# A change to a kernel

A Trainium2 kernel in raw Bass. Each change is traced through the code before it is run; then its result is given, and at the end why.

## The inputs

From the reference program:

~~~python
kernel_name = 'mk_recurrent_d2_jaxref_r8_05c400'
~~~

The reference program's inputs, by name, type and shape:

~~~text
L0_attn_X: float32 [4, 1024, 128]
L0_attn_W_qkv: float32 [128, 3072]
L0_attn_W_out: float32 [1024, 128]
L0_ffn_router_w: float32 [8, 128]
L0_ffn_w_fc: float32 [8, 512, 128]
L0_ffn_w_proj: float32 [8, 128, 512]
L0_ffn_shared_fc: float32 [512, 128]
L0_ffn_shared_proj: float32 [128, 512]
L1_attn_dt: float32 [64]
L1_attn_A: float32 [64]
L1_attn_Bmat: float32 [128, 64]
L1_attn_C: float32 [64, 128]
L1_attn_D: float32 [128]
L1_attn_norm_w: float32 [128]
L1_ffn_w_gate: float32 [352, 128]
L1_ffn_w_up: float32 [352, 128]
L1_ffn_w_down: float32 [128, 352]
~~~

## The kernel

This version passes the check below. Parts that the changes do not touch are left out, as marked.

~~~python
import concourse.bass as bass
from concourse import mybir
from contextlib import ExitStack
F32 = mybir.dt.float32
F32R = mybir.dt.float32r
U32 = mybir.dt.uint32
ALU = mybir.AluOpType
ACT = mybir.ActivationFunctionType
AX = mybir.AxisListType
B, T, D = 4, 1024, 128
NT = B * T
P = 128
TILES = NT // P
TPB = T // P
CH = 512
NCH = NT // CH
H, DH = 16, 64
PAIRS = H // 2
NM = 8
K2R = DH + NM
NPR = 8
ADD0 = 8
E, FF = 8, 512
ROUTED = -(-(2 * NT // CH + E - 1) // 4) * 4
FT = FF // P
S = 64
INNER = 352
IB = [(0, 128), (128, 128), (256, 96)]
BLK = 16
LN_EPS = 1e-5
RMS_EPS = 1e-6
# ... lines 32 to 48 left out
def rest_of_w_qkv(nc, g, src):
    nc.gpsimd.tensor_tensor(g.w_lo[:, :, :].rearrange("p c d -> p (c d)"), src,
                            g.w_hi[:, :, :].rearrange("p c d -> p (c d)").bitcast(F32), ALU.subtract).then_inc(g.wlo_staged, 1)
def layer0_norm_and_router(nc, ctx, g):
# ... lines 53 to 72 left out
    before = sb("before", [P, P], F32)
# ... lines 74 to 113 left out
    def tiles(b):
        return slice(b * TPB, (b + 1) * TPB)
    def cols(b):
        return slice(b * T, (b + 1) * T)
    with nc.Block() as block:
# ... lines 119 to 121 left out
                sp.dma_start(x_tok[:, tiles(b), :], g.inp["X"][b].rearrange("(n p) d -> p n d", p=P)).then_inc(x_in[b], 16)
# ... lines 123 to 161 left out
        def _(act):
            for b in range(B):
                act.wait_ge(xt_ready, b + 1)
                nc.scalar.activation(g.xh[:, cols(b)], ps_t[b % 2][:, :], ACT.Copy).then_inc(hi_done, 1)
            act.wait_ge(g.attn_w_in, 48)
            nc.scalar.activation(g.wo[0][:, :], g.wout[:, 0, :], ACT.Copy)
            nc.scalar.activation(g.wo[1][:, :], g.wout[:, 1, :], ACT.Copy)
            nc.scalar.activation(g.w_hi[:, :, :], g.qkv[:, 0, :, :], ACT.Copy).then_inc(g.w_staged, 1)
            act.wait_ge(gap_done, B)
            nc.scalar.activation(ratio[:, :], gap[:, :], ACT.Exp).then_inc(ratio_done, 1)
        @block.vector
        def _(v):
            n = 0
            def step(ins):
                nonlocal n
                n += 1
                ins.then_inc(route, 1)
                v.wait_ge(route, n)
            def moments(b):
                v.wait_ge(x_in[b], 16)
                for t in range(TPB):
                    ins = nc.vector.bn_stats(stats[:, b % 2, t, :], x_tok[:, b * TPB + t, :])
                ins.then_inc(stats_done, 1)
                v.wait_ge(stats_done, 2 * b + 1)
                for t in range(TPB):
                    ins = nc.vector.bn_aggr(mv[:, b, t, :], stats[:, b % 2, t, :])
                ins.then_inc(stats_done, 1)
                v.wait_ge(stats_done, 2 * b + 2)
                nc.vector.tensor_scalar(var_eps[:, b, :], mv[:, b, :, 1], LN_EPS, None, ALU.add).then_inc(var_done, 1)
            def normalise(b):
                v.wait_ge(rstd_done, b + 1)
                for t in range(TPB):
                    x = x_tok[:, b * TPB + t, :]
                    ins = nc.vector.tensor_scalar(x, x, mv[:, b, t, 0:1], rstd[:, b, t:t + 1], ALU.subtract, ALU.mult)
                ins.then_inc(xn_done, 1)
            def low(b):
                v.wait_ge(hi_done, b + 1)
                nc.vector.tensor_tensor(g.xl[:, cols(b)], ps_t[b % 2][:, :], g.xh[:, cols(b)].bitcast(F32), ALU.subtract).then_inc(lo_done, 1)
            def two_largest(b):
# ... lines 201 to 206 left out
                for t in range(b * TPB, (b + 1) * TPB):
                    ins = nc.vector.max(top[:, t, :], logits[:, t, :])
                step(ins)
                nc.vector.tensor_tensor(gap[:, r], top[:, r, 1], top[:, r, 0], ALU.subtract).then_inc(gap_done, 1)
# ... lines 211 to 259 left out
            for k in range(2):
                ins = nc.vector.tensor_reduce(pos_f[:, k, :], mine[k][:, :, :], AX.X, ALU.add)
            step(ins)
            step(nc.vector.tensor_copy(g.pos[:, :, :], pos_f[:, :, :]))
            step(nc.vector.tensor_tensor(past[:, :, :], tile_no[:, :].unsqueeze(2).to_broadcast([P, ROUTED, E]),
                                         ends[:, :].unsqueeze(1).to_broadcast([P, ROUTED, E]), ALU.is_ge))
            step(nc.vector.tensor_reduce(owner[:, :], past[:, :, :], AX.X, ALU.add))
            step(nc.vector.tensor_scalar(owner[:, :], owner[:, :], float(E - 1), float(P), ALU.min, ALU.mult))
            step(nc.vector.tensor_scalar(g.tile_w[:, :], owner[:, :], row_no[:, 0:1], None, ALU.add))
        @block.tensor
        def _(pe):
            def transposed(b):
                pe.wait_ge(xn_done, b + 1)
                if b >= 2:
                    pe.wait_ge(lo_done, b - 1)
                for t in range(TPB):
                    ins = nc.tensor.transpose(ps_t[b % 2][:, t * P:(t + 1) * P], x_tok[:, b * TPB + t, :], g.ident[:, :])
                ins.then_inc(xt_ready, 1)
            def router(b):
                pe.wait_ge(lo_done, b + 1)
                if b >= 2:
                    pe.wait_ge(lg_done, b - 1)
                for t in range(TPB):
                    tok = slice(b * T + t * P, b * T + (t + 1) * P)
                    out = ps_lg[b % 2][:, t * E:(t + 1) * E]
                    nc.tensor.matmul(out, g.xh[:, tok], rw_hi[:, :], start=True, stop=False)
                    nc.tensor.matmul(out, g.xh[:, tok], rw_lo[:, :], start=False, stop=False)
                    ins = nc.tensor.matmul(out, g.xl[:, tok], rw_hi[:, :], start=False, stop=True)
                ins.then_inc(lg_ready, 1)
# ... lines 289 to 303 left out
def expert_tiles(nc, ctx, g, routed):
    sb, pb, sem = g.scope(ctx)
    tag = "r_" if routed else "s_"
    NTI = ROUTED if routed else NCH
    NS = 4
    NI = NTI // NS
    NB = NS * FT
    LAST = NI - 1
    LAG = 5
    NZ = 4
    NH = 8
    NO = 2
    NW = 2 if routed else 1
    NX = 2
# ... lines 318 to 364 left out
    def is_int(i, value):
        return isinstance(i, int) and i == value
    def near(i, k, n):
        if k < 0:
            return None if is_int(i, 0) else (i - 1, k + n)
        if k >= n:
            return None if is_int(i, LAST) else (i + 1, k - n)
        return i, k
    def tile(i, s):
        return near(i, s, NS)
    def blk(i, q):
        return near(i, q, NB)
    def turns(eng, body):
        body(0)
        if LAST > 1:
            with eng.Fori(1, LAST) as i:
                body(i)
        body(LAST)
    with nc.Block() as block:
        @block.sync
        def _(sp):
            if not routed:
                sp.dma_start(w_raw[0][:, :], g.inp["shared_d"]).then_inc(w_in[0], 16)
                return
            def load(i, s):
                sp.dma_start(x_raw[s][:, :, :], g.rows[bass.ds((i * NS + s) * CH, CH), :].rearrange("(n p) d -> p n d", p=P)).then_inc(x_in[s], 16)
            for s in range(NS):
                load(0, s)
            with sp.Fori(1, NI) as i:
                for s in range(NS):
                    sp.wait_ge(xt_ready, (i - 1) * NS + s + 1)
                    load(i, s)
        @block.tensor
        def _(pe):
            def tokens(i, s):
                pe.wait_ge(x_in[s], i * 16 + 16)
                if not (is_int(i, 0) and s == 0):
                    pe.wait_ge(xlo_done, i * NS + s)
                for t in range(CH // P):
                    ins = nc.tensor.transpose(ps_x[:, t * P:(t + 1) * P], x_raw[s][:, t, :], g.ident[:, :])
                ins.then_inc(xt_ready, 1)
            def up(i, q):
                s, j = divmod(q, FT)
                if j == 0:
                    if routed:
                        pe.wait_ge(xlo_done, i * NS + s + 1)
                        pe.wait_ge(uplo_done, i * NS + s + 1)
                    elif is_int(i, 0) and s == 0:
                        pe.wait_ge(uplo_done, 1)
                pe.wait_ge(relu_done, i * NB + q + 1)
# ... lines 415 to 425 left out
            def down(i, q):
                s, j = divmod(q, FT)
                if j == 0:
                    if routed:
                        pe.wait_ge(dnlo_done, i * NS + s + 1)
                    elif is_int(i, 0) and s == 0:
                        pe.wait_ge(dnlo_done, 1)
                    pe.wait_ge(o_done, i * NS + s + 1)
# ... lines 434 to 440 left out
            def token_rows(i, s):
                pe.wait_ge(o_done, NO + i * NS + s + 1)
                pe.wait_ge(y_done, i * NS + s + 1)
                for t in range(CH // P):
                    ins = nc.tensor.transpose(ps_y[:, t * P:(t + 1) * P], oT[s % NO][:, t * P:(t + 1) * P], g.ident[:, :])
                ins.then_inc(y_ready, 1)
            def body(i):
                for q in range(NB):
                    s, j = divmod(q, FT)
                    up(i, q)
                    if routed and j == 0 and tile(i, s + 1):
                        tokens(*tile(i, s + 1))
                    if routed and j == 2 and tile(i, s - 2):
                        token_rows(*tile(i, s - 2))
                    if blk(i, q - LAG):
                        down(*blk(i, q - LAG))
# ... lines 457 to 475 left out
        def _(act):
            def weights(i, s, part):
                cols = slice(part * FF, (part + 1) * FF)
                if part == 0:
                    act.wait_ge(w_in[s], i * 16 + 16)
                elif not (is_int(i, 0) and s < NW):
                    act.wait_ge(down_done, NH + (i * NS + s - NW + 1) * FT)
                nc.scalar.activation(w_hi[s % NW][:, cols], w_raw[s][:, cols], ACT.Copy).then_inc((uphi_done, dnhi_done)[part], 1)
            def tokens(i, s):
                act.wait_ge(xt_ready, i * NS + s + 1)
                nc.scalar.activation(x_hi[s % NX][:, :], ps_x, ACT.Copy).then_inc(xhi_done, 1)
            def relu(i, q):
                act.wait_ge(z_ready, i * NB + q + 1)
                act.wait_ge(sq_done, i * NB + q + 1)
                nc.scalar.activation(r[:, q % NZ, :], ps_z[q % NZ][:, :], ACT.Relu).then_inc(relu_done, 1)
            def high(i, q):
                act.wait_ge(sq_done, NZ + i * NB + q + 1)
                act.wait_ge(down_done, i * NB + q + 1)
                nc.scalar.activation(h_hi[:, q % NH, :], r2[:, q % NH, :], ACT.Copy).then_inc(hi_done, 1)
            def result(i, s):
                act.wait_ge(down_done, NH + (i * NS + s + 1) * FT)
                if routed:
                    act.wait_ge(y_ready, i * NS + s + 1)
                    dst = oT[s % NO][:, :]
                else:
                    dst = oT_all[:, bass.ds((i * NS + s) * CH, CH)]
                nc.scalar.activation(dst, ps_o[s % NO][:, :], ACT.Copy).then_inc(o_done, 1)
            def store(i, s):
                act.wait_ge(y_done, i * NS + s + 2)
                act.dma_start(g.results[bass.ds((i * NS + s) * CH, CH), :].rearrange("(n p) d -> p n d", p=P), y_row[s][:, :, :]).then_inc(y_out[s], 16)
            def body(i):
                for q in range(NB):
                    s, j = divmod(q, FT)
                    relu(i, q)
                    if blk(i, q - 2):
                        high(*blk(i, q - 2))
                    if routed and j == 0 and tile(i, s + 1):
                        tokens(*tile(i, s + 1))
                        weights(*tile(i, s + 1), 0)
                    if routed and j == 1:
                        if not (is_int(i, 0) and s == 0):
                            weights(i, s, 1)
                        if tile(i, s - 3):
                            store(*tile(i, s - 3))
                    if j == 1 and tile(i, s - 2):
                        result(*tile(i, s - 2))
            act.sem_inc(relu_done, NZ)
# ... lines 523 to 544 left out
        def _(pool):
# ... lines 546 to 552 left out
            def weight_rows(i, s):
                if not is_int(i, 0):
                    pool.wait_ge(dnlo_done, (i - 1) * NS + s + 1)
                nc.gpsimd.tensor_copy(w_row[s][:, :], g.tile_w[:, bass.ds(i * NS + s, 1)]).then_inc(row_done, 1)
            def weights(s):
                nc.gpsimd.indirect_dma_start(w_raw[s][:, :], None, g.inp["experts_d"],
                                             bass.IndirectOffsetOnAxis(ap=w_row[s][:, 0:1], axis=0)).then_inc(w_in[s], 16)
            def body(i):
                for q in range(NB):
                    s, j = divmod(q, FT)
                    ahead = tile(i, s + NS - 1)
                    if j == 2 and ahead:
                        pool.wait_ge(row_done, ahead[0] * NS + ahead[1] + 1)
                    pool.wait_ge(relu_done, NZ + i * NB + q + 1)
                    pool.wait_ge(lo_done, i * NB + q + 1)
                    nc.gpsimd.tensor_tensor(r2[:, q % NH, :], r[:, q % NZ, :], r[:, q % NZ, :], ALU.mult).then_inc(sq_done, 1)
                    if j == 1 and ahead:
                        weight_rows(*ahead)
                    if j == 2 and ahead:
                        weights(ahead[1])
            pool.sem_inc(sq_done, NZ)
# ... lines 574 to 580 left out
        def _(v):
            def rest(i, s, part):
                cols = slice(part * FF, (part + 1) * FF)
                v.wait_ge((uphi_done, dnhi_done)[part], i * NS + s + 1)
                nc.vector.tensor_tensor(w_lo[s % NW][:, cols], w_raw[s][:, cols], w_hi[s % NW][:, cols].bitcast(F32),
                                        ALU.subtract).then_inc((uplo_done, dnlo_done)[part], 1)
            def tokens(i, s):
                v.wait_ge(xhi_done, i * NS + s + 1)
                nc.vector.tensor_tensor(x_lo[s % NX][:, :], ps_x, x_hi[s % NX][:, :].bitcast(F32), ALU.subtract).then_inc(xlo_done, 1)
            def square(i, q):
                v.wait_ge(relu_done, NZ + i * NB + q + 1)
                v.wait_ge(lo_done, i * NB + q + 1)
                nc.vector.tensor_tensor(r2[:, q % NH, :], r[:, q % NZ, :], r[:, q % NZ, :], ALU.mult).then_inc(sq_done, 1)
            def low(i, q):
                v.wait_ge(hi_done, i * NB + q + 1)
                nc.vector.tensor_tensor(h_lo[:, q % NH, :], r2[:, q % NH, :], h_hi[:, q % NH, :].bitcast(F32), ALU.subtract).then_inc(lo_done, 1)
            def token_rows(i, s):
                v.wait_ge(y_ready, NO + i * NS + s + 1)
                if not is_int(i, 0):
                    v.wait_ge(y_out[s], i * 16)
                nc.vector.tensor_copy(y_row[s][:, :, :].rearrange("p t d -> p (t d)"), ps_y).then_inc(y_done, 1)
            def body(i):
                for q in range(NB):
# ... lines 604 to 608 left out
                    if not routed:
                        continue
                    if j == 0 and tile(i, s + 1):
                        tokens(*tile(i, s + 1))
                        rest(*tile(i, s + 1), 0)
                    if j == 1 and not (is_int(i, 0) and s == 0):
                        rest(i, s, 1)
                    if j == 3 and tile(i, s - 2):
                        token_rows(*tile(i, s - 2))
            v.sem_inc(lo_done, NH)
# ... lines 619 to 643 left out
def layer0_attention(nc, ctx, g):
    sb, pb, sem = g.scope(ctx)
    N = B * PAIRS
    KT = T // P
    STEPS = 2 * KT
    CK = 2 * STEPS
    SCALE = DH ** -0.5
    HALVES = 16
    PER_STEP = HALVES // KT
    EARLY = 2
    COPIED = 4 * 16
    PARTS = 4
    ADDS = 2 * (KT - 1)
    qkv, wout, w_hi, w_lo, wo = g.qkv, g.wout, g.w_hi, g.w_lo, g.wo
    K2, probs, psum_k, mask, ones = g.K2, g.probs, g.psum_k, g.mask, g.ones
    w_in, preset, w_staged, wlo_staged, add_done = g.attn_w_in, g.preset, g.w_staged, g.wlo_staged, g.add_done
    Q1 = [[sb(f"Q1_{p}{x}", [P, T], F32R) for x in range(2)] for p in range(2)]
    Q2 = [[sb(f"Q2_{p}{x}", [K2R, T], F32R) for x in range(2)] for p in range(2)]
    K1 = [[sb(f"K1_{p}{x}", [P, T], F32R) for x in range(2)] for p in range(2)]
    vT = sb("vT", [P, T], F32)
    V = [sb(f"V{p}", [P, KT, 2 * DH], F32) for p in range(2)]
    rden = sb("rden", [P, CH], F32)
    attn = sb("attn", [P, CH], F32)
    mxh = sb("mxh", [P, NM, 2], F32)
    mx = sb("mx", [P, NM], F32)
    warm = sb("warm", [P, 1], F32)
    x_rows = sb("x_rows", [P, D], F32)
    at_rows = sb("at_rows", [P, 2, 1], U32)
    ps_s = [pb(f"ps_s{i}", [P, CH]) for i in range(2)]
    ps_m = [pb(f"ps_m{i}", [P, CH]) for i in range(2)]
    ps_v = [pb(f"ps_v{i}", [P, CH]) for i in range(2)]
    ps_x = [pb(f"ps_x{i}", [P, CH]) for i in range(2)]
    s_ready = sem("s_ready")
    p_done = sem("p_done")
    pv_done = sem("pv_done")
    m_ready = sem("m_ready")
    m_done = sem("m_done")
    mx_done = sem("mx_done")
    q2_done = sem("q2_done")
    x_ready = sem("x_ready")
    hi_done = sem("qk_hi_done")
    k_copied = sem("k_copied")
    q_copied = sem("q_copied")
    xa_done = sem("xa_done")
    xv_done = sem("xv_done")
    picked = sem("picked")
    scattered = sem("scattered")
    attn_done = sem("attn_done")
    LIST = [("K0", 0, "v"), ("K1", 1, "v"), ("den1", 2, "v"), ("Q0", 3, "v"), ("max1", 6, "v"), ("out1", 7, "v"),
            ("Q1", 8, "v"), ("V0", 9, "a"), ("den0", 10, "v"), ("V1", 11, "a"), ("VT0", 13, "a"), ("max0", 14, "v"),
            ("out0", 14, "v"), ("VT1", 15, "a")]
    FIRST = ["K0", "K1", "Q0", "Q1", "V0", "V1", "VT0", "max0", "VT1"]
    DVE_AT = {1: ["K0"], 2: ["K1"], 3: ["rec1 0", "rec1 1"], 4: ["Q0"], 5: ["rec1 2", "rec1 3"], 6: ["attn1"],
              7: ["max1"], 8: ["out1"], 9: ["Q1"], 11: ["rec0 0", "rec0 1"], 12: ["rec0 2", "rec0 3"], 13: ["attn0"],
              15: ["max0", "out0"]}
    LAST = ["den1", "out1"]
    PLACE = {name: i for i, (name, _, _) in enumerate(LIST)}
    STEP = {t: [name for name, step, _ in LIST if step == t] for t in range(STEPS)}
    READER = {name: r for name, _, r in LIST}
    PER = {c: sum(r == c for r in READER.values()) for c in "av"}
    AHEAD = {c: sum(READER[n] == c for n in FIRST) for c in "av"}
    READ = {"a": xa_done, "v": xv_done}
    def nth(n, name):
        if n is N:
            return N * len(LIST) + len(FIRST) + LAST.index(name) + 1
        return FIRST.index(name) + 1 if n is None else n * len(LIST) + len(FIRST) + PLACE[name] + 1
    def reads(n, name):
        c = READER[name]
        if n is None:
            return sum(READER[k] == c for k in FIRST[:FIRST.index(name) + 1])
        if n is N:
            return N * PER[c] + AHEAD[c] + LAST.index(name) + 1
        return n * PER[c] + AHEAD[c] + sum(r == c for _, _, r in LIST[:PLACE[name] + 1])
    def rounded(n, name):
        names = FIRST if n is None else [k for k, _, _ in LIST]
        upto = sum(k[0] in "KQ" for k in names[:names.index(name) + 1])
        return upto if n is None else n * 4 + 4 + upto
    def bank(n, name):
        u = FIRST.index(name) + 1 if n is None else len(FIRST) + 1 + PLACE[name]
        return ps_x[u % 2]
    def added(t):
        hf, kt = divmod(t, KT)
        return hf * ADDS + 2 * max(kt, 1)
    def half_rows(t):
        unit, at = divmod(t + KT + EARLY, KT)
        return unit, range(at * PER_STEP, (at + 1) * PER_STEP)
    def pairs(eng):
        with eng.Fori(0, N // 2) as i:
            for par in range(2):
                yield i * 2 + par, par
    with nc.Block() as block:
        @block.sync
        def _(sp):
            def copies(n, par):
                for name in ("K0", "K1", "Q0", "Q1"):
                    sp.wait_ge(hi_done, rounded(n, name))
                    cols = slice(int(name[1]) * CH, (int(name[1]) + 1) * CH)
                    for x in range(2):
                        if name[0] == "K":
                            sp.dma_start(K1[par][x][DH:P, cols].bitcast(F32), K1[par][x][0:DH, cols].bitcast(F32)).then_inc(k_copied, 16)
                        else:
                            sp.dma_start(Q2[par][x][0:DH, cols].bitcast(F32), Q1[par][x][0:DH, cols].bitcast(F32)).then_inc(q_copied, 16)
            copies(None, 0)
            for n, par in pairs(sp):
                copies(n, 1 - par)
            sp.wait_ge(k_copied, COPIED * (N + 1))
            sp.wait_ge(q_copied, COPIED * (N + 1))
        @block.tensor
        def _(pe):
            def other(n, par, name, b):
                o = bank(n, name)
                if n is None:
                    i = FIRST.index(name)
                    if i >= 2:
                        pe.wait_ge(READ[READER[FIRST[i - 2]]], reads(n, FIRST[i - 2]))
                elif n is N:
                    pe.wait_ge(xa_done, N * PER["a"] + AHEAD["a"])
                    pe.wait_ge(xv_done, N * PER["v"] + AHEAD["v"])
                elif PLACE[name] >= 2:
                    before = LIST[PLACE[name] - 2][0]
                    pe.wait_ge(READ[READER[before]], reads(n, before))
                elif name == "K0":
                    pe.wait_ge(xv_done, n * PER["v"] + AHEAD["v"])
                else:
                    pe.wait_ge(xa_done, n * PER["a"] + AHEAD["a"])
                if name[0] in "KQ" or name in ("V0", "V1"):
                    c = "QKV".index(name[0])
                    tok = bass.ds(b * T + int(name[1]) * CH, CH)
                    if name == "K0":
                        pe.wait_ge(w_staged, 1 if n is None else n + 2)
                        pe.wait_ge(wlo_staged, 1 if n is None else n + 2)
                    nc.tensor.matmul(o[:, :], w_hi[:, c, :], g.xh[:, tok], start=True, stop=False)
                    nc.tensor.matmul(o[:, :], w_hi[:, c, :], g.xl[:, tok], start=False, stop=False)
                    ins = nc.tensor.matmul(o[:, :], w_lo[:, c, :], g.xh[:, tok], start=False, stop=True)
                elif name in ("VT0", "VT1"):
                    pe.wait_ge(xa_done, reads(n, "V" + name[2]))
                    for t in range(CH // P):
                        col = int(name[2]) * CH + t * P
                        ins = nc.tensor.transpose(o[:, t * P:(t + 1) * P], vT[:, col:col + P], g.ident[:, :])
                elif name in ("max0", "max1"):
                    unit = 0 if n is None else n * 2 + (1 if name == "max1" else 2)
                    pe.wait_ge(mx_done, unit + 1)
                    ins = nc.tensor.matmul(o[DH:K2R, 0:P], mx[:, :], g.ident[:, :], start=True, stop=True)
                elif name in ("den0", "den1"):
                    hf = int(name[3])
                    pe.wait_ge(add_done, ADD0 + n * 2 * ADDS + (0 if hf else ADDS))
                    for x in range(2):
                        rows = slice(x * DH, (x + 1) * DH)
                        ins = nc.tensor.matmul(o[rows, :], ones[:, :], psum_k[hf][x][:, :], start=True, stop=True)
                else:
                    hf = int(name[3])
                    pe.wait_ge(attn_done, n * 2 + (1 if hf else 2))
                    ins = nc.tensor.matmul(o[:, :], wo[1 - par if hf else par][:, :], attn[:, :], start=True, stop=True)
                ins.then_inc(x_ready, 1)
            def half_row(unit, i, par, hf):
                x, t, kh = i // 8, i // 2 % 4, i % 2
                if not (isinstance(unit, int) and unit * HALVES + i < 2):
                    pe.wait_ge(m_done, unit * HALVES + i - 1)
                q = hf * CH + t * P
                nc.tensor.matmul(ps_m[i % 2][:, :], Q1[par][x][:, q:q + P], K1[par][x][:, kh * CH:(kh + 1) * CH],
                                 start=True, stop=True).then_inc(m_ready, 1)
            def values(n, par, t):
                hf, kt = divmod(t, KT)
                for x in range(2):
                    k = 2 * t + x
                    pe.wait_ge(p_done, n * CK + k + 1)
                    rows = slice(x * DH, (x + 1) * DH)
                    nc.tensor.matmul(ps_v[hf][rows, :], V[par][:, kt, rows], probs[:, k % NPR, :],
                                     start=kt == 0, stop=kt == KT - 1).then_inc(pv_done, 1)
            pe.wait_ge(preset, 3)
            for name in FIRST:
                if name == "max0":
                    pe.wait_ge(xv_done, reads(None, "Q1"))
                    pe.wait_ge(k_copied, COPIED)
                    for i in range(HALVES):
                        half_row(0, i, 0, 0)
                other(None, 0, name, 0)
            for i in range(EARLY * PER_STEP):
                half_row(1, i, 0, 1)
            for x in range(2):
                nc.tensor.matmul(ps_v[1][x * DH:(x + 1) * DH, :], ones[:, :], probs[:, x, :], start=True, stop=True)
            for n, par in pairs(pe):
                b = (n + 1) // PAIRS % B
                for t in range(STEPS):
                    hf, kt = divmod(t, KT)
                    keys, qs = slice(kt * P, (kt + 1) * P), slice(hf * CH, (hf + 1) * CH)
                    if t == 0:
                        pe.wait_ge(q_copied, COPIED * (n + 1))
                    if kt == 0:
                        pe.wait_ge(q2_done, n * 4 + 2 * hf + 2)
                    if t == KT - EARLY:
                        pe.wait_ge(xv_done, reads(n, "Q0"))
                        pe.wait_ge(k_copied, COPIED * (n + 2))
                    if t == STEPS - EARLY:
                        pe.wait_ge(xv_done, reads(n, "Q1"))
                    unit, halves = half_rows(t)
                    for x in range(2):
                        if t:
                            pe.wait_ge(p_done, n * CK + 2 * t + x - 1)
                        nc.tensor.matmul(ps_s[x][:, :], K1[par][x][:, keys], Q1[par][x][:, qs], start=True, stop=False)
                        nc.tensor.matmul(ps_s[x][:, :], K2[par][x][:, keys], Q2[par][x][:, qs],
                                         start=False, stop=True).then_inc(s_ready, 1)
                        half_row(n * 2 + unit, halves[x], par if unit == 1 else 1 - par, unit % 2)
                    for name in STEP[t]:
                        other(n, par, name, b)
                    if t >= 3 and t % 2:
                        values(n, par, t - 3)
                        values(n, par, t - 2)
                values(n, par, STEPS - 2)
                values(n, par, STEPS - 1)
            for name in LAST:
                other(N, 0, name, 0)
        @block.scalar
        def _(act):
            def stage(n, par):
                nc.scalar.activation(wo[1 - par][:, :], wout[:, bass.ds((n + 1) % PAIRS, 1), :].rearrange("p a d -> p (a d)"), ACT.Copy)
                nc.scalar.activation(w_hi[:, :, :].rearrange("p c d -> p (c d)"),
                                     qkv[:, bass.ds((n + 2) % PAIRS, 1), :, :].rearrange("p a c d -> p (a c d)"),
                                     ACT.Copy).then_inc(w_staged, 1)
            def read(n, name, par):
                if READER[name] == "v" and name[0] not in "KQ":
                    return
                o = bank(n, name)
                act.wait_ge(x_ready, nth(n, name))
                if name[0] in "KQ":
                    cols = slice(int(name[1]) * CH, (int(name[1]) + 1) * CH)
                    for x in range(2):
                        rows = o[x * DH:(x + 1) * DH, :]
                        ins = nc.scalar.activation((K1 if name[0] == "K" else Q1)[par][x][0:DH, cols], rows, ACT.Copy)
                    ins.then_inc(hi_done, 1)
                elif name in ("V0", "V1"):
                    cols = slice(int(name[1]) * CH, (int(name[1]) + 1) * CH)
                    nc.scalar.activation(vT[:, cols], o[:, :], ACT.Copy).then_inc(xa_done, 1)
                elif name in ("VT0", "VT1"):
                    half = int(name[2])
                    tiles = V[par][:, 4 * half:4 * half + 4, :].rearrange("p t d -> p (t d)")
                    nc.scalar.activation(tiles, o[:, :], ACT.Copy).then_inc(xa_done, 1)
            act.wait_ge(preset, 3)
            nc.scalar.activation(warm[:, :], ones[:, 0:1], ACT.Exp)
            for name in FIRST:
                read(None, name, 0)
                if name == "V1":
                    nc.scalar.activation(w_hi[:, :, :], qkv[:, 1, :, :], ACT.Copy).then_inc(w_staged, 1)
            for n, par in pairs(act):
# ... lines 888 to 906 left out
            def pick(n):
                nc.gpsimd.tensor_copy(x_rows[:, :], g.x_tok[:, bass.ds(n * D, D)]).then_inc(picked, 1)
                nc.gpsimd.tensor_copy(at_rows[:, :, :], g.pos[:, :, bass.ds(n, 1)]).then_inc(picked, 1)
            def scatter(k):
                nc.gpsimd.indirect_dma_start(g.rows[:, :], bass.IndirectOffsetOnAxis(ap=at_rows[:, k, 0:1], axis=0),
                                             x_rows[:, :], None).then_inc(scattered, 16)
            pick(0)
            for n, par in pairs(pool):
                for t in range(STEPS):
                    hf, kt = divmod(t, KT)
                    if t == 1:
                        pool.wait_ge(picked, n * 2 + 2)
                    if kt == 1:
                        pool.wait_ge(x_ready, nth(n, "den1") if hf else nth(n, "den0") - len(LIST))
                    if kt:
                        for x in range(2):
                            k = 2 * t + x
                            pool.wait_ge(p_done, n * CK + k + 1)
                            if kt > 1:
                                pool.wait_ge(add_done, ADD0 + n * 2 * ADDS + hf * ADDS + 2 * (kt - 2) + x + 1)
                            acc = psum_k[hf][x][:, :]
                            nc.gpsimd.tensor_tensor(acc, probs[:, (k - 2) % NPR, :] if kt == 1 else acc,
                                                    probs[:, k % NPR, :], ALU.add).then_inc(add_done, 1)
                    if kt == 1:
                        scatter(hf)
                    if t == 12:
                        pool.wait_ge(w_staged, n + 3)
                        rest_of_w_qkv(nc, g, qkv[:, bass.ds((n + 2) % PAIRS, 1), :, :].rearrange("p a c d -> p (a c d)"))
                pool.wait_ge(scattered, (n + 1) * 2 * 16)
                pick((n + 1) % TILES)
            pool.wait_ge(scattered, 2 * TILES * 16)
        @block.vector
        def _(v):
            def half_max(unit, i):
                v.wait_ge(m_ready, unit * HALVES + i + 1)
                if i == 0 and not (isinstance(unit, int) and unit == 0):
                    v.wait_ge(mx_done, unit)
                nc.vector.tensor_reduce(mxh[:, i // 2, i % 2:i % 2 + 1], ps_m[i % 2][:, :], AX.X, ALU.max).then_inc(m_done, 1)
                if i == HALVES - 1:
                    v.wait_ge(m_done, unit * HALVES + HALVES)
                    nc.vector.tensor_reduce(mx[:, :], mxh[:, :, :], AX.X, ALU.max).then_inc(mx_done, 1)
            def inverse(n, hf, part):
                name = f"den{hf}"
                cols = slice(part * P, (part + 1) * P)
                v.wait_ge(x_ready, nth(n, name))
                ins = nc.vector.reciprocal(rden[:, cols], bank(n, name)[:, cols])
                if part == PARTS - 1:
                    ins.then_inc(xv_done, 1)
            def normalise(n, hf):
                v.wait_ge(xv_done, reads(n, f"den{hf}"))
                if hf == 0:
                    v.wait_ge(pv_done, n * CK + CK // 2)
                nc.vector.tensor_tensor(attn[:, :], ps_v[hf][:, :], rden[:, :], ALU.mult).then_inc(attn_done, 1)
            def read(n, name, par):
                if READER[name] != "v":
                    return
                o = bank(n, name)
                if name[0] in "KQ":
                    v.wait_ge(hi_done, rounded(n, name))
                    cols = slice(int(name[1]) * CH, (int(name[1]) + 1) * CH)
                    for x in range(2):
                        hi = K1 if name[0] == "K" else Q1
                        low = K2[par][x][0:DH, cols] if name[0] == "K" else Q1[par][x][DH:P, cols]
                        ins = nc.vector.tensor_tensor(low, o[x * DH:(x + 1) * DH, :], hi[par][x][0:DH, cols].bitcast(F32), ALU.subtract)
                    ins.then_inc(xv_done, 1)
                elif name[:3] == "max":
                    hf = int(name[3])
                    v.wait_ge(x_ready, nth(n, name))
                    for x in range(2):
                        ins = nc.vector.tensor_tensor(
                            Q2[1 - par if hf else par][x][DH:K2R, hf * CH:(hf + 1) * CH].rearrange("p (j q) -> p j q", j=4),
                            o[DH:K2R, 0:P].unsqueeze(1).to_broadcast([NM, 4, P]),
                            mask[DH:K2R, x, :].rearrange("p (j q) -> p j q", j=4), ALU.mult)
                        ins.then_inc(q2_done, 1)
                    v.wait_ge(q2_done, 2 if n is None else n * 4 + (4 if hf else 6))
                    v.sem_inc(xv_done, 1)
                else:
                    unit = n * 2 + (B * PAIRS * 2 - 1 if name == "out1" else 0)
                    v.wait_ge(x_ready, nth(n, name))
                    pair = unit // 2 % N
                    tok = bass.ds(pair // PAIRS * T + int(name[3]) * CH, CH)
                    nc.vector.tensor_tensor(g.sT[:, tok], o[:, :], g.sT[:, tok], ALU.add).then_inc(xv_done, 1)
            v.wait_ge(w_in, 48)
            for name in FIRST:
                if name == "max0":
                    for i in range(HALVES):
                        half_max(0, i)
                read(None, name, 0)
            for i in range(EARLY * PER_STEP):
                half_max(1, i)
            for n, par in pairs(v):
                for t in range(STEPS):
                    for what in DVE_AT.get(t, []):
                        if what[:3] == "rec":
                            inverse(n, int(what[3]), int(what[5]))
                        elif what[:4] == "attn":
                            normalise(n, int(what[4]))
                        else:
                            read(n, what, 1 - par)
                    unit, halves = half_rows(t)
                    for i in halves:
                        half_max(n * 2 + unit, i)
            for part in range(PARTS):
                inverse(N, 1, part)
            normalise(N, 1)
            read(N, "out1", 0)
QS = 7
MAGIC = 1.5 * 2.0 ** 22
def quantise(nc, v, q_step, base, streams):
    n = len(streams)
    for k in range(QS):
        for i, (x, s, rs, val, m) in enumerate(streams):
            p, nb, _ = x.shape
            wide = [p, nb, BLK]
            if k:
                v.wait_ge(q_step, base + (k - 1) * n + i + 1)
            if k == 0:
                ins = nc.vector.tensor_reduce(s, x, AX.X, ALU.max, apply_absolute_value=True)
            elif k == 1:
                ins = nc.vector.tensor_scalar(s, s, 1.0 / 6.0, 1e-12, ALU.mult, ALU.max)
            elif k == 2:
                ins = nc.vector.reciprocal(rs, s)
            elif k == 3:
                ins = nc.vector.scalar_tensor_tensor(val, x, 1.0 - 2.0 ** -23, rs.unsqueeze(2).to_broadcast(wide), ALU.mult, ALU.mult)
            elif k == 4:
                ins = nc.vector.tensor_scalar(m.bitcast(U32), val.bitcast(U32), 0x7F800000, None, ALU.bitwise_and)
            elif k == 5:
                ins = nc.vector.tensor_scalar(m, m, 1.0, MAGIC, ALU.max, ALU.mult)
            else:
                ins = nc.vector.tensor_tensor(val, val, m, ALU.add)
            ins.then_inc(q_step, 1)
def layer1(nc, ctx, g):
    sb, pb, sem = g.scope(ctx)
    TC = CH // P
    NBX = TC * D // BLK
    NBI = INNER // BLK
    HT = TC // 2
    HALF = T // CH
    LAST = NCH - 1
# ... lines 1046 to 1074 left out
    def scratch(name, nb):
        return (sb(name + "_s", [P, nb], F32), sb(name + "_rs", [P, nb], F32),
                sb(name + "_val", [P, nb, BLK], F32), sb(name + "_m", [P, nb, BLK], F32))
# ... lines 1078 to 1142 left out
    def rows(b):
        return slice(b * TPB, (b + 1) * TPB)
    def blocks(ap):
        return ap.rearrange("p (n k) -> p n k", k=BLK)
    def chunks(body):
        def run(eng):
            body(0)
            body(1)
            with eng.Fori(2, LAST - 2) as c:
                body(c)
            body(LAST - 2)
            body(LAST - 1)
            body(LAST)
        return run
    def first(c):
        return isinstance(c, int) and c == 0
    def no_input(c):
        return isinstance(c, int) and c >= LAST - 2
    def no_result(c):
        return isinstance(c, int) and c < 2
    def last(c):
        return isinstance(c, int) and c == LAST
    def no_hidden(c):
        return isinstance(c, int) and c >= LAST - 1
    def streams_before(c):
        return 5 + 3 * c - (c - (LAST - 2) if no_hidden(c) else 0)
    def steps_before(c):
        return QS * streams_before(c)
    A_END, B_END, X_END = QS, 3 * QS - 1, 3 * QS
    with nc.Block() as block:
# ... lines 1173 to 1189 left out
        def _(pool):
            def scaled(out, q, n):
                s, _, val, m = q
                nb = val.shape[1]
                nc.gpsimd.tensor_tensor(val[:, :, :], val[:, :, :], m[:, :, :], ALU.subtract).then_inc(grid_done, 1)
                pool.wait_ge(grid_done, n + 1)
                return nc.gpsimd.tensor_tensor(out, val[:, :, :], s[:, :].unsqueeze(2).to_broadcast([P, nb, BLK]), ALU.mult)
# ... lines 1197 to 1211 left out
            def hidden(c, half):
                for t in range(half * HT, (half + 1) * HT):
                    pool.wait_ge(sg_done, c * TC + t + 1)
                    nc.gpsimd.tensor_tensor(h[:, bass.ds(c % 2, 1), t, :].rearrange("p a i -> p (a i)"),
                                            sg[:, t % 2, :], up[:, t % 2, :], ALU.mult).then_inc(h_done, 1)
            def quantised_input(c, end, n):
                pool.wait_ge(q_step, end)
                if not first(c):
                    pool.wait_ge(xT_ready, c)
                scaled(xq[:, :, :].rearrange("p t (n k) -> p (t n) k", k=BLK), q_x, n).then_inc(xq_done, 1)
# ... lines 1222 to 1237 left out
            def body(c):
# ... lines 1239 to 1241 left out
                for i, end in enumerate((A_END, 2 * QS if no_input(c) else B_END)):
                    pool.wait_ge(q_step, steps_before(c) + end)
                    scaled(hq[:, i * HT:(i + 1) * HT, :].rearrange("p t (n k) -> p (t n) k", k=BLK), q_h[i],
                           n + i).then_inc(hq_done, 1)
                    if i == 0 and not last(c):
                        hidden(c + 1, 0)
                        hidden(c + 1, 1)
# ... lines 1249 to 1257 left out
            def weights():
                act.wait_ge(wT_ready, 1)
                for k in range(2):
                    nc.scalar.activation(wT_gu[:, k * INNER:(k + 1) * INNER], ps_c[:, k * CH:k * CH + INNER], ACT.Copy)
                for j, (lo, n) in enumerate(IB):
                    ins = nc.scalar.activation(wT_dn[0:n, j, :], ps_d[0:n, j * P:(j + 1) * P], ACT.Copy)
                ins.then_inc(wT_done, 1)
            def rms_rows(b):
                act.wait_ge(xn_done, b + 1)
                act.wait_ge(rstd_step, 5 * b + 5)
                for t in range(TPB):
                    ins = nc.scalar.activation(u[:, t, :], xn[:, b * TPB + t, :], ACT.Copy, scale=rrms[:, b % 2, t:t + 1])
                ins.then_inc(u_done, 1)
            def normed_T(b):
                act.wait_ge(uT_ready, b + 1)
                nc.scalar.activation(uT[:, :], ps_c[:, :], ACT.Copy, scale=nw[:, 0:1]).then_inc(uT_done, 1)
            def state_inputs(b):
                act.wait_ge(up_ready, b + 1)
                r = slice(b % 2 * S, (b % 2 + 1) * S)
                nc.scalar.activation(ud[r, b // 2, :], ps_d[r, :], ACT.Copy, scale=dts[r, 0:1]).then_inc(ud_done, 1)
            def input_T(c):
                act.wait_ge(xT_ready, c + 1)
                nc.scalar.activation(xqT[:, :], ps_x, ACT.Copy).then_inc(xqT_done, 1)
            def gate_up(c):
                for t in range(TC):
                    act.wait_ge(gu_ready, c * TC + t + 1)
                    if not first(c) or t >= 2:
                        act.wait_ge(h_done, c * TC + t - 1)
                    nc.scalar.activation(sg[:, t % 2, :], ps_gate[t % 2], ACT.Silu)
                    nc.scalar.activation(up[:, t % 2, :], ps_up[t % 2], ACT.Copy).then_inc(sg_done, 1)
            def gate(c):
                act.wait_ge(dn_ready, c + 1)
                if not first(c):
                    act.wait_ge(pr2_done, c)
                nc.scalar.activation(g1[:, :], ps_x, ACT.Silu).then_inc(g1_done, 1)
            def finish(c):
                act.wait_ge(o_ready, c + 1)
                act.wait_ge(stored, c * 16 + 1)
                nc.scalar.activation(out_t[:, :, :].rearrange("p t d -> p (t d)"), ps_o, ACT.Copy).then_inc(o_done, 1)
# ... lines 1297 to 1313 left out
            def recurrence(half):
                act.wait_ge(prT_ready, B)
                for c in range(half * NCH // 2, (half + 1) * NCH // 2):
                    act.wait_ge(y_ready, c + 1)
                    nc.scalar.activation(g.sT[:, c * CH:(c + 1) * CH], ps_h[c % 2], ACT.Identity, bias=dcol[:, 0:1]).then_inc(y_done, 1)
# ... lines 1319 to 1342 left out
            def step(ins):
                nonlocal n
                n += 1
                ins.then_inc(chain, 1)
                v.wait_ge(chain, n)
# ... lines 1348 to 1351 left out
            def decays():
                v.wait_ge(et_done, 1)
                step(nc.vector.tensor_scalar(et[:, :], et[:, :], 1.0, None, ALU.add))
                step(nc.vector.reciprocal(dts[:, :], et[:, :]))
                step(nc.vector.tensor_scalar(acol[:, :].bitcast(U32), acol[:, :].bitcast(U32), 0x7FFFFFFF, None, ALU.bitwise_and))
                step(nc.vector.tensor_tensor(decay[:, :], acol[:, :], dts[:, :], ALU.mult))
                step(nc.vector.tensor_scalar(decay[:, :], decay[:, :], -1.0, None, ALU.mult))
                v.sem_inc(dts_done, 1)
# ... lines 1360 to 1376 left out
            def normalise(b):
                v.wait_ge(rstd_step, 5 * b + 1)
                for t in range(TPB):
                    i = b * TPB + t
                    ins = nc.vector.tensor_scalar(xn[:, i, :], x1[:, i, :], mv[:, b % 2, t, 0:1], rstd[:, b % 2, t:t + 1],
                                                  ALU.subtract, ALU.mult)
                ins.then_inc(xn_done, 1)
            def input_rows(c):
                return xn[:, bass.ds(c * TC, TC), :].rearrange("p t (n k) -> p (t n) k", k=BLK)
            def states_of(q):
                v.wait_ge(a_done, 1)
                v.wait_ge(ud_done, 2 * q + 2)
                nc.vector.tensor_tensor_scan(states[:, q, :], decay[:, 0:1].to_broadcast([P, T]), ud[:, q, :], 0.0,
                                             ALU.mult, ALU.add).then_inc(scan_done, 1)
# ... lines 1391 to 1430 left out
            def gated(c):
                if first(c):
                    v.wait_ge(y_done, NCH // 2)
                elif isinstance(c, int):
                    v.wait_ge(y_done, NCH)
                v.wait_ge(g1_done, c + 1)
                if not first(c):
                    v.wait_ge(o_ready, c)
                nc.vector.tensor_tensor(pr2[:, :], g.sT[:, bass.ds(c * CH, CH)], g1[:, :], ALU.mult).then_inc(pr2_done, 1)
# ... lines 1440 to 1444 left out
            def attended(b):
                if b >= 2:
                    pe.wait_ge(x1_done, b - 1)
                for t in range(TPB):
                    tok = slice(b * T + t * P, b * T + (t + 1) * P)
                    ins = nc.tensor.transpose((ps_a, ps_b)[b % 2][:, t * P:(t + 1) * P], g.sT[:, tok], g.ident[:, :])
                ins.then_inc(prT_ready, 1)
            def weights():
                pe.wait_ge(wq_done, 2)
                pe.wait_ge(ud_done, 1)
                for k in range(2):
                    for j, (lo, n) in enumerate(IB):
                        nc.tensor.transpose(ps_c[:, k * CH + lo:k * CH + lo + n], wq_gu[0:n, 3 * k + j, :], g.ident[0:n, 0:n])
                for j, (lo, n) in enumerate(IB):
                    ins = nc.tensor.transpose(ps_d[0:n, j * P:(j + 1) * P], wq_dn[:, lo:lo + n], g.ident[:, :])
                ins.then_inc(wT_ready, 1)
# ... lines 1461 to 1477 left out
            def input_T(c):
                pe.wait_ge(xq_done, c + 1)
                for t in range(TC):
                    ins = nc.tensor.transpose(ps_x[:, t * P:(t + 1) * P], xq[:, t, :], g.ident[:, :])
                ins.then_inc(xT_ready, 1)
            def gate_up(c):
                pe.wait_ge(xqT_done, c + 1)
                for t in range(TC):
                    if not first(c) or t >= 2:
                        pe.wait_ge(sg_done, c * TC + t - 1)
                    tok = slice(t * P, (t + 1) * P)
                    nc.tensor.matmul(ps_gate[t % 2], xqT[:, tok], wT_gu[:, 0:INNER], start=True, stop=True)
                    nc.tensor.matmul(ps_up[t % 2], xqT[:, tok], wT_gu[:, INNER:2 * INNER], start=True, stop=True).then_inc(gu_ready, 1)
            def token_rows(c):
                pe.wait_ge(pr2_done, c + 1)
                for t in range(TC):
                    o = ps_o[:, t * P:(t + 1) * P]
                    nc.tensor.matmul(o, pr2[:, t * P:(t + 1) * P], g.ident[:, :], start=True, stop=False)
                    ins = nc.tensor.matmul(o, g.ident[:, :], x1[:, bass.ds(c * TC + t, 1), :].rearrange("p a d -> p (a d)"), start=False, stop=True)
                ins.then_inc(o_ready, 1)
# ... lines 1498 to 1512 left out
            def recurrence(half):
                for c in range(half * NCH // 2, (half + 1) * NCH // 2):
                    q, k = divmod(c, HALF)
                    pe.wait_ge(scan_done, q // 2 + 1)
                    if c >= 2:
                        pe.wait_ge(y_done, c - 1)
                    r = slice(q % 2 * S, (q % 2 + 1) * S)
                    nc.tensor.matmul(ps_h[c % 2], cmat[r, :], states[r, q // 2, k * CH:(k + 1) * CH], start=True, stop=True).then_inc(y_ready, 1)
# ... lines 1521 to 1551 left out
class Shared:
    def __init__(self, nc):
        self.nc = nc
    def scope(self, ctx):
        nc = self.nc
        def sb(name, shape, dt):
            return ctx.enter_context(nc.sbuf_tensor(name, shape, dt))
        def pb(name, shape):
            return ctx.enter_context(nc.psum_tensor(name, shape, F32))
        def sem(name):
            return ctx.enter_context(nc.semaphore(name))
        return sb, pb, sem
def program(nc, args, out):
# ... lines 1565 to 1567 left out
    g.rows = nc.dram_tensor("rows", (ROUTED * CH, D), F32, kind="Internal").ap()
    g.results = nc.dram_tensor("results", (ROUTED * CH, D), F32, kind="Internal").ap()
# ... lines 1570 to 1594 left out
def layouts(np, a):
    c = np.ascontiguousarray
    def both(fc, proj):
        n = fc.shape[0]
        up = fc.transpose(0, 2, 1)
        dn = proj.transpose(0, 2, 1).reshape(n, FT, P, D).transpose(0, 2, 1, 3).reshape(n, P, FF)
        return c(np.concatenate([up, dn], axis=2).reshape(n * P, 2 * FF))
# ... lines 1602 to 1608 left out
    return {
# ... lines 1610 to 1622 left out
        "dt_d": c(np.tile(a["L1_attn_dt"], 2).reshape(P, 1)),
        "A_d": c(np.tile(a["L1_attn_A"], 2).reshape(P, 1)),
# ... lines 1625 to 1632 left out
def kernel(**inputs):
# ... lines 1634 to 1638 left out
    for name, value in layouts(np, {k: np.asarray(v) for k, v in inputs.items()}).items():
        arrays[f"in_{name}"] = value
        args[name] = nc.dram_tensor(f"in_{name}", value.shape, mybir.dt.from_np(value.dtype), kind="ExternalInput").ap()
    out = nc.dram_tensor("out_x", (B, T, D), F32, kind="ExternalOutput").ap()
# ... lines 1643 to 1646 left out
~~~

## The check

Each version is built for the chip and then run in the instruction-level simulator with its race detector on. The run must end, and the outputs must be finite and agree with the reference within bounds. A version can fail by a data race, a semaphore race, a deadlock, NaN or inf, wrong values, a read of memory that it has not written, or a refusal by the build. The simulator fills memory that was never written with NaN and refuses most reads of bytes that still belong to an earlier tile.

## Change 1, to the kernel above

~~~diff
--- before.py
+++ after.py
@@ -692,7 +692,8 @@
     LIST = [("K0", 0, "v"), ("K1", 1, "v"), ("den1", 2, "v"), ("Q0", 3, "v"), ("max1", 6, "v"), ("out1", 7, "v"),
             ("Q1", 8, "v"), ("V0", 9, "a"), ("den0", 10, "v"), ("V1", 11, "a"), ("VT0", 13, "a"), ("max0", 14, "v"),
             ("out0", 14, "v"), ("VT1", 15, "a")]
-    FIRST = ["K0", "K1", "Q0", "Q1", "V0", "V1", "VT0", "max0", "VT1"]
+    FIRST = ["K0", "Q0", "K1", "Q1", "V0", "V1", "VT0", "max0", "VT1"]
+    FIRST_HALVES = {"K1": range(0, 2), "Q1": range(2, 8), "VT0": range(8, HALVES)}
     DVE_AT = {1: ["K0"], 2: ["K1"], 3: ["rec1 0", "rec1 1"], 4: ["Q0"], 5: ["rec1 2", "rec1 3"], 6: ["attn1"],
               7: ["max1"], 8: ["out1"], 9: ["Q1"], 11: ["rec0 0", "rec0 1"], 12: ["rec0 2", "rec0 3"], 13: ["attn0"],
               15: ["max0", "out0"]}
@@ -738,6 +739,8 @@
                 for name in ("K0", "K1", "Q0", "Q1"):
                     sp.wait_ge(hi_done, rounded(n, name))
                     cols = slice(int(name[1]) * CH, (int(name[1]) + 1) * CH)
+                    if n is None and name == "K1":
+                        sp.wait_ge(k_copied, COPIED // 2)
                     for x in range(2):
                         if name[0] == "K":
                             sp.dma_start(K1[par][x][DH:P, cols].bitcast(F32), K1[par][x][0:DH, cols].bitcast(F32)).then_inc(k_copied, 16)
@@ -796,7 +799,7 @@
                     ins = nc.tensor.matmul(o[:, :], wo[1 - par if hf else par][:, :], attn[:, :], start=True, stop=True)
                 ins.then_inc(x_ready, 1)
             def half_row(unit, i, par, hf):
-                x, t, kh = i // 8, i // 2 % 4, i % 2
+                x, t, kh = i // 4 % 2, i % 4, i // 8
                 if not (isinstance(unit, int) and unit * HALVES + i < 2):
                     pe.wait_ge(m_done, unit * HALVES + i - 1)
                 q = hf * CH + t * P
@@ -812,12 +815,15 @@
                                      start=kt == 0, stop=kt == KT - 1).then_inc(pv_done, 1)
             pe.wait_ge(preset, 3)
             for name in FIRST:
-                if name == "max0":
-                    pe.wait_ge(xv_done, reads(None, "Q1"))
-                    pe.wait_ge(k_copied, COPIED)
-                    for i in range(HALVES):
-                        half_row(0, i, 0, 0)
                 other(None, 0, name, 0)
+                for i in FIRST_HALVES.get(name, ()):
+                    if i == 0:
+                        pe.wait_ge(xv_done, reads(None, "Q0"))
+                        pe.wait_ge(k_copied, COPIED // 2)
+                    if i == HALVES // 2:
+                        pe.wait_ge(xv_done, reads(None, "K1"))
+                        pe.wait_ge(k_copied, COPIED)
+                    half_row(0, i, 0, 0)
             for i in range(EARLY * PER_STEP):
                 half_row(1, i, 0, 1)
             for x in range(2):
@@ -941,7 +947,7 @@
                 v.wait_ge(m_ready, unit * HALVES + i + 1)
                 if i == 0 and not (isinstance(unit, int) and unit == 0):
                     v.wait_ge(mx_done, unit)
-                nc.vector.tensor_reduce(mxh[:, i // 2, i % 2:i % 2 + 1], ps_m[i % 2][:, :], AX.X, ALU.max).then_inc(m_done, 1)
+                nc.vector.tensor_reduce(mxh[:, i % 8, i // 8:i // 8 + 1], ps_m[i % 2][:, :], AX.X, ALU.max).then_inc(m_done, 1)
                 if i == HALVES - 1:
                     v.wait_ge(m_done, unit * HALVES + HALVES)
                     nc.vector.tensor_reduce(mx[:, :], mxh[:, :, :], AX.X, ALU.max).then_inc(mx_done, 1)
@@ -988,10 +994,9 @@
                     nc.vector.tensor_tensor(g.sT[:, tok], o[:, :], g.sT[:, tok], ALU.add).then_inc(xv_done, 1)
             v.wait_ge(w_in, 48)
             for name in FIRST:
-                if name == "max0":
-                    for i in range(HALVES):
-                        half_max(0, i)
                 read(None, name, 0)
+                for i in FIRST_HALVES.get(name, ()):
+                    half_max(0, i)
             for i in range(EARLY * PER_STEP):
                 half_max(1, i)
             for n, par in pairs(v):
~~~

### Trace

1. The diff, hunk by hunk.
 - `FIRST` swaps to K0, Q0, K1, Q1, then as before. `FIRST_HALVES` is new: K1 has 0-1, Q1 has 2-7, VT0 has 8-15. It touches everything derived from `FIRST`: `nth`, `reads`, `rounded`, `bank`.
 - SP `copies`: a new wait `k_copied >= COPIED // 2` before the K1 copies, only for `n is None`.
 - `half_row`: new map `x, t, kh = i // 4 % 2, i % 4, i // 8`, for every unit; it reads Q1 and K1 and writes `ps_m`.
 - PE prologue: the half rows of unit 0 spread after K1, Q1 and VT0, with new waits on `xv_done` and `k_copied`; the block before max0 goes, with `reads(None, "Q1")` and `k_copied >= COPIED`.
 - `half_max`: `mxh[:, i % 8, i // 8]`.
 - DVE prologue: half maxima spread likewise, after `read`.

2. Numbers from `FIRST`. `nth`: K0 1, Q0 2, K1 3, Q1 4, V0 5, V1 6, VT0 7, max0 8, VT1 9. `reads` on `xv_done`: K0 1, Q0 2, K1 3, Q1 4, max0 5. On `xa_done`: V0 1, V1 2, VT0 3, VT1 4. `rounded`: 1, 2, 3, 4 in the new order. `AHEAD` stays v 5 and a 4, so the loop's offsets do not move. `bank` gives ps_x[1] to K0, K1, V0, VT0, VT1, and ps_x[0] to Q0, Q1, V1, max0. All three engines iterate the same `FIRST`, so the increments occur in the order counted.

3. Does any ps_x bank get rewritten before its reader ends? PE in `other` waits for FIRST[i-2]: K1 waits `xv_done` 1 (K0), Q1 waits 2 (Q0), V0 waits 3 (K1), V1 waits 4 (Q1), VT0 waits `xa_done` 1, max0 waits 2, VT1 waits 3. Each named item used the same bank. The DVE reader of a K or Q item itself waits `hi_done`, so ACT's read of that bank precedes the `xv_done` increment. The Trainium skill's PSUM page says two engines on one bank and quadrant collide even when both read; here ACT, then DVE, then PE are chained by semaphores. Closed.

4. The new half-row map. Unit 0, i=0: x 0, t 0, kh 0. i=3: x 0, t 3, kh 0. i=4: x 1, t 0, kh 0. i=7: x 1, t 3, kh 0. i=8: x 0, t 0, kh 1. i=15: x 1, t 3, kh 1. All 16 combinations occur once. Old column was `i // 2` = 4x + t; new column `i % 8` = 4x + t as well, and `i // 8` = kh within width 2 of `mxh` [P, 8, 2]. The final reduce over the last axis therefore gives the same `mx` column per (x, t). The max matmul and mask keep their meaning.

5. Do the first eight half rows read only written bytes? They read `Q1[0][x][:, q:q+P]` with hf 0, columns 0-511, all 128 rows, and `K1[0][x][:, 0:512]`. Rows 0-63 of Q1 come from ACT (Q0), rows 64-127 from DVE's Q0 subtraction. At i=0 PE waits `xv_done` 2, which DVE posts after `hi_done` 2. ACT's K0 write is `hi_done` 1, earlier on that chain. Rows 64-127 of K1 come from the K0 DMAs, x=0 and x=1, 16 each, total 32 = `COPIED // 2`. Good only if no K1 copy can contribute to that 32.

6. That is the question for the semaphore. SP issues K0 x0, K0 x1, then for K1 waits `hi_done` 3, then `k_copied` 32, then issues. So nothing but the K0 pair can bring the count to 32. The Trainium skill's DMA page warns that two DMAs in flight on one semaphore make intermediate counts ambiguous; here 32 is the full total of every DMA issued so far, hence not intermediate. PE's second wait of 64 is the total of all four. SP then meets `hi_done` 2 for Q0 (already passed, since 3 was awaited) and 4 for Q1.

7. While PE reads the first halves, others write: ACT writes K1 hi into columns 512-1023, the K1 DMAs write rows 64-127 of the same columns, ACT and DVE write Q1 columns 512-1023. All are disjoint from columns 0-511, so no byte is shared.

8. Half rows 8-15 read K1 columns 512-1023. At i=8 PE waits `xv_done` 3, implying `hi_done` 3, and `k_copied` 64. Q1 columns are still 0-511. Closed by the `if i == HALVES // 2` lines.

9. The removed `pe.wait_ge(xv_done, reads(None, "Q1"))` guarded columns 512-1023 of Q1 for `half_row(1, i, 0, 1)`, i 0-3, after the loop. Is it replaced? V1 is FIRST[5], and its `other` waits for FIRST[3] = Q1, `xv_done` 4, on the same PE queue before those half rows. Closed. Unit 1's own K columns are covered by 64.

10. Deadlock, walked on the queues. PE: K0, Q0, K1 (needs xv 1), halves 0, 1 (xv 2, k_copied 32), Q1, halves 2-7. DVE: K0, Q0, K1 lows, maxima 0, 1, Q1 low, maxima 2-7, then 8-15, max0. Half 2 needs `m_done` 1, half 3 needs 2; both come before DVE's Q1 low. Half 4 needs `m_done` 3, the maximum of half 2, which sits behind Q1 low; that needs `hi_done` 4, from ACT after `x_ready` 4, and PE has issued Q1 already. Q1 low does not depend on halves 2-7 or later ones. V0, V1 and VT0 need xv 3, xv 4 and xa 1; none depends on maxima 8-15. Half 8 needs `m_done` 7, then 15 needs 14. max0 needs `mx_done` 1, posted after `m_done` 16. DVE's max0 read waits `x_ready` 8. No cycle.

11. `ps_m` reuse: half i waits `m_done >= 16*unit + i - 1`, which is the completed read of half i-2, same bank. Unit 1, i=0 waits 15. `half_max(1, 0)` waits `mx_done` 1 before overwriting `mxh`.

12. Loop units, since the map changes there too. At t=0 halves are 4, 5 of unit 1; t=5 ends 14, 15. At t=6 unit 2 starts, after `xv_done` for Q0 and `k_copied` 64(n+2), so both K halves are in place whatever kh comes first. At t=14 unit 3 starts after Q1's wait. Each unit's last half remains at the same step, and it uses the same parity buffers, so the next overwrite keeps its distance. Loop SP copies still go K0, K1, Q0, Q1 with LIST-based `rounded`; the new wait is skipped.

13. Definitions: `HALVES` = 16 precedes `FIRST_HALVES`; indices are Python integers; operands keep engine and memory. ACT's pair loop lies in left-out lines, and nothing in the diff changes the counters it could use.

14. Weighing: no fault found. The riskiest new access is the read of K1 rows 64-127, columns 0-511, at `k_copied` 32, closed by SP's `sp.wait_ge(k_copied, COPIED // 2)` before the K1 copies. The second is unit 1's Q1 read, closed by V1's wait. The forecast is a pass.

Verdict before the run: it passes the check (chance of passing: 91 in 100).

### Result

The version passed the check.

## Why change 1 passed

A near version failed with a semaphore race:

~~~text
SemaphoreRace: SP (I-575) increments semaphore 137:k_copied from 32 to 48 and is not ordered after PE (I-657)'s wait for it >= 32, which can be met by SP (I-572) (incremented it to 16), SP (I-573) (incremented it to 32) and also by SP (I-573) (incremented it to 32) and this update: on hardware the wait may pass after either.
~~~

From that version to this one:

~~~diff
--- before.py
+++ after.py
@@ -740,4 +740,6 @@
                     sp.wait_ge(hi_done, rounded(n, name))
                     cols = slice(int(name[1]) * CH, (int(name[1]) + 1) * CH)
+                    if n is None and name == "K1":
+                        sp.wait_ge(k_copied, COPIED // 2)
                     for x in range(2):
                         if name[0] == "K":
~~~

It holds because the first half rows read K1 rows 64-127, columns 0-511, once `pe.wait_ge(k_copied, COPIED // 2)` passes. That wait, for 32, must mean that both K0 copies have landed. Each copy adds 16 to `k_copied`, and the K1 copies add to the same semaphore. SP's `sp.wait_ge(k_copied, COPIED // 2)` before the K1 copies keeps them unissued until the K0 pair has delivered all 32.

The near version lacks only those two lines. Its message says that PE (I-657)'s wait for `>= 32` can be met by SP (I-572) and SP (I-573), and also by SP (I-573) and SP (I-575), which takes the count "from 32 to 48". The I-572 and I-573 increments to 16 and 32 fit the K0 pair, and I-575 is then the first K1 copy, the next that SP issues on `k_copied`.

The rule comes from the message and from the Trainium skill's DMA page: with two DMAs in flight on one semaphore, an intermediate value does not tell which bytes have landed. On a chip the near version could therefore let PE read K1 rows that are still unwritten (not run).

Before the change PE's only prologue wait on `k_copied` was for `COPIED`, 64, the total of all four copies, so no partial count mattered. The later wait for 64 remains such a total.

The trace in hindsight. Step 6 decided it: it asked whether anything but the K0 pair can bring `k_copied` to 32, and closed that with SP's wait. The near version's message confirms that exact risk.

Recounted and in agreement: `COPIED // 2` = 32, bank parities, `m_done` thresholds for halves 2 to 15, unit 1's wait of 15, and halves 4, 5 at t=0.

Step 13 rests partly on left-out lines, ACT's pair loop; the pass settles that doubt for the simulator. The pass also agrees with steps 9 and 10, on the removed Q1 wait and on deadlock.

To carry over. When a change replaces a wait for a DMA semaphore's full total by a wait for part of it, check that no later DMA on that semaphore can be issued before the part has been reached.
